# A change to a kernel

A Trainium2 kernel in raw Bass for eight cores. Each change is traced through the code before it is run; then its result is given, and at the end why.

## The inputs

From the reference program:

~~~python
kernel_name = 'mk_seq_preln_d1_jaxref_2048_32a997'
def setup_inputs(seed: int = 0):
    np.random.seed(seed)
    _w = jnp.asarray
    def _L0_attn_setup():
        import jax, jax.numpy as jnp
        import numpy as np
        D_MODEL = 2048
        D_INNER = 4096
        LN_EPS = 1e-05
        key = jax.random.key(seed)
        k1, k2, k3, k4 = jax.random.split(key, 4)
        B, S = (2, 4096)
        x = jax.random.normal(k1, (B, S, D_MODEL), dtype=jnp.float32)
        gamma = jnp.ones((D_MODEL,), dtype=jnp.float32)
        beta = jnp.zeros((D_MODEL,), dtype=jnp.float32)
        W_in = jax.random.normal(k2, (2 * D_INNER, D_MODEL), dtype=jnp.float32) * 0.02
        W_out = jax.random.normal(k3, (D_MODEL, D_INNER), dtype=jnp.float32) * 0.02
        dt_min, dt_max = (0.001, 0.1)
        dt = jax.random.uniform(k4, (D_INNER,), dtype=jnp.float32) * (dt_max - dt_min) + dt_min
        return {'x': x, 'gamma': gamma, 'beta': beta, 'W_in': W_in, 'W_out': W_out, 'dt': dt}
    _L0_attn_in = _L0_attn_setup()
    def _L0_ffn_setup():
        import jax, jax.numpy as jnp
        import numpy as np
        DIM = 2048
        HID = 5632
        ZERO_POINT = 128.0
        def _qlinear(x, wq, scale):
            W = (wq.astype(jnp.float32) - ZERO_POINT) * scale[:, None]
            return jnp.einsum('bsd,hd->bsh', x, W)
        key = jax.random.key(seed)
        ks = jax.random.split(key, 7)
        B, S = (4, 2048)
        sg = jax.random.uniform(ks[1], (HID,)) * (0.02 / np.sqrt(DIM)) + 0.0001
        su = jax.random.uniform(ks[3], (HID,)) * (0.02 / np.sqrt(DIM)) + 0.0001
        sd = jax.random.uniform(ks[5], (DIM,)) * (0.02 / np.sqrt(HID)) + 0.0001
        return {'x': jax.random.normal(ks[0], (B, S, DIM), dtype=jnp.float32), 'wq_gate': jax.random.randint(ks[2], (HID, DIM), 0, 256, dtype=jnp.int32), 's_gate': sg, 'wq_up': jax.random.randint(ks[4], (HID, DIM), 0, 256, dtype=jnp.int32), 's_up': su, 'wq_down': jax.random.randint(ks[6], (DIM, HID), 0, 256, dtype=jnp.int32), 's_down': sd}
    _L0_ffn_in = _L0_ffn_setup()
    _d = {
        "L0_attn_x": _L0_attn_in["x"],
        "L0_attn_gamma": _L0_attn_in["gamma"],
        "L0_attn_beta": _L0_attn_in["beta"],
        "L0_attn_W_in": _L0_attn_in["W_in"],
        "L0_attn_W_out": _L0_attn_in["W_out"],
        "L0_attn_dt": _L0_attn_in["dt"],
        "L0_ffn_wq_gate": _L0_ffn_in["wq_gate"],
        "L0_ffn_s_gate": _L0_ffn_in["s_gate"],
        "L0_ffn_wq_up": _L0_ffn_in["wq_up"],
        "L0_ffn_s_up": _L0_ffn_in["s_up"],
        "L0_ffn_wq_down": _L0_ffn_in["wq_down"],
        "L0_ffn_s_down": _L0_ffn_in["s_down"],
    }
    _x0 = _d["L0_attn_x"]
    _d["L0_attn_x"] = jax.random.normal(jax.random.fold_in(jax.random.key(seed), 1), (4, 8192, 2048), dtype=_x0.dtype)
    del _x0
    return _d
~~~

## The kernel

This version passes the check below. Parts that the changes do not touch are left out, as marked.

~~~python
import contextlib
import numpy as np
import concourse.bass as bass
import concourse.mybir as mybir
from concourse.bass_utils import run_bass_kernel_spmd
from concourse.alu_op_type import AluOpType as OP
F32 = mybir.dt.float32
BF16 = mybir.dt.bfloat16
F16 = mybir.dt.float16
I32 = mybir.dt.int32
AF = mybir.ActivationFunctionType
AX = mybir.AxisListType.X
NCORES = 8
TPC = 4096
NB = 4
T = 1024
HT = 512
D = 2048
ND = 16
NE = 16
NM = 8
NGU = 22
EPS = 1e-5
GROUPS = []
for _b in range(NB):
    for _p in range(2):
        GROUPS += [("in", _b, _p, _i) for _i in range(NE)]
        GROUPS += [("out", _b, _p, _i) for _i in range(NM)]
for _b in range(NB):
    for _p in range(2):
        GROUPS += [("gu", _b, _p, _i) for _i in range(NGU)]
        GROUPS += [("dn", _b, _p, _i) for _i in range(NM)]
NG = len(GROUPS)
KIND = [g[0] for g in GROUPS]
PH2 = [g[0] in ("gu", "dn") for g in GROUPS]
KC = [11 if g[0] == "dn" else 8 for g in GROUPS]
def ordinals(kinds):
    out, count = [], 0
    for k in KIND:
# ... lines 40 to 42 left out
IN_NO = ordinals(("in",))
GU_NO = ordinals(("gu",))
R_NO = ordinals(("out", "dn"))
STAGE_NO = ordinals(())
_s = -1
for _n, _g in enumerate(GROUPS):
    if _g[3] == 0 and _g[0] in ("in", "gu"):
        _s += 1
    STAGE_NO[_n] = _s
RING = 21504
def ring_place(n):
    kind, b, pt, i = GROUPS[n]
# ... lines 55 to 59 left out
    if kind == "gu":
# ... lines 61 to 64 left out
LO = [ring_place(n)[0] for n in range(NG)]
PLACE = [ring_place(n)[1] for n in range(NG)]
HI = [LO[n] + 7 * KC[n] * 128 for n in range(NG)]
FLIP = [GROUPS[n][0] == "gu" and GROUPS[n][2] == 1 for n in range(NG)]
# ... lines 69 to 71 left out
    over = [m for m in range(max(0, n - 6), n) if LO[m] < hi and lo < HI[m]]
    return over[-1] if over else -1
FREE = [freed_by(n, slab_at(n, 0), slab_at(n, 0) + 4 * KC[n] * 128) for n in range(NG)]
FREE_S = [freed_by(n, slab_at(n, 4), slab_at(n, 4) + 3 * KC[n] * 128) for n in range(NG)]
W_COUNT = []
_c = [0] * 8
for _n in range(NG):
    _c[PLACE[_n]] += 1
    W_COUNT.append(16 * _c[PLACE[_n]])
LATE = [FREE[n] >= 0 and FREE[n] == n - 2 for n in range(NG)]
R_BUF, R_USE, R_PRIOR = [], [], []
_users = [[], [], []]
for _n in range(NG):
    _k = GROUPS[_n][3] % (3 if KIND[_n] == "out" else 2)
    R_BUF.append(_k)
    R_USE.append(len(_users[_k]))
    R_PRIOR.append(_users[_k][-1] if _users[_k] else -1)
    if KIND[_n] in ("out", "dn"):
        _users[_k].append(_n)
def pass_at(n):
    kind, b, pt, i = GROUPS[n]
    if kind == "out" and i == 0:
        kind, i = "in", NE
    if kind == "in":
        if b < NB - 1:
            return ("x", b + 1, i) if pt == 1 else None
        return ("f" if pt == 1 else "m", 0, i)
# ... lines 99 to 104 stand in the diff
    xt_in = nc.dram_tensor("xt", [NB, ND, 128, T], F32, kind="ExternalInput")
    winq = nc.dram_tensor("winq", [32, 128, 4096], F32, kind="ExternalInput")
    woutq = nc.dram_tensor("woutq", [2, NM, 128, 4096], F32, kind="ExternalInput")
    wguq = nc.dram_tensor("wguq", [44, 128, 4096], I32, kind="ExternalInput")
    wdnq = nc.dram_tensor("wdnq", [2, NM, 128, 5632], I32, kind="ExternalInput")
    cst_in = nc.dram_tensor("cst", [128, 136], F32, kind="ExternalInput")
    idm_in = nc.dram_tensor("idm", [128, 128], F32, kind="ExternalInput")
    dtr_in = nc.dram_tensor("dtr", [4096], F32, kind="ExternalInput")
    out_hbm = nc.dram_tensor("out", [NB, ND, 128, T], F32, kind="ExternalOutput")
    xs = nc.dram_tensor("xs", [NB, ND, 128, T], F32, kind="Internal")
    xa_s = nc.dram_tensor("xa_s", [NB, 4, 128, 4096], BF16, kind="Internal")
    xf_s = nc.dram_tensor("xf_s", [NB, 4, 128, 4096], F16, kind="Internal")
    wout_s = nc.dram_tensor("wout_s", [2, NM, 128, 4096], BF16, kind="Internal")
    wdn_s = nc.dram_tensor("wdn_s", [2, NM, 128, 5632], F16, kind="Internal")
    row1_s = nc.dram_tensor("row1_s", [NB, 5, T], F32, kind="Internal")
    row2_s = nc.dram_tensor("row2_s", [NB, 2, T], F32, kind="Internal")
    with contextlib.ExitStack() as st:
        def sb(name, shape, dt):
            return st.enter_context(nc.sbuf_tensor(name, shape, dt))
        X = sb("X", [128, 7 * 8 * HT], BF16)
        H = sb("H", [128, 7 * 11 * HT], BF16)
        ring = sb("ring", [128, RING], BF16)
        e12 = sb("e12", [128, 2048], F32)
        e3 = sb("e3", [128, HT], F32)
        rr = sb("rr", [128, 4096], F32)
        ch0 = sb("ch0", [128, T], F32)
# ... lines 131 to 141 left out
        bank_a = [st.enter_context(nc.psum_tensor(f"pa{i}", [128, HT], F32)) for i in range(3)]
        bank_b = [st.enter_context(nc.psum_tensor(f"pb{i}", [128, HT], F32)) for i in range(2)]
        bank_c = [st.enter_context(nc.psum_tensor(f"pc{i}", [128, HT], F32)) for i in range(2)]
        bank_s = st.enter_context(nc.psum_tensor("ps", [128, HT], F32))
        sems = []
        def sem(name):
            s = st.enter_context(nc.semaphore("s_" + name))
            sems.append(s)
            return s
        s_p = [None] + [sem(f"p{k}") for k in range(1, 8)]
        s_lnst = sem("lnst")
        s_e1, s_e2, s_e3 = sem("e1"), sem("e2"), sem("e3")
        s_g1, s_sz, s_sg, s_sil = sem("g1"), sem("sz"), sem("sg"), sem("sil")
        s_sqr, s_aff, s_rt1, s_rt2, s_dtexp, s_x0, s_rowe = (sem("sqr"), sem("aff"), sem("rt1"), sem("rt2"),
                                                             sem("dtexp"), sem("x0"), sem("rowe"))
        s_tr = sem("tr")
        s_c11, s_c12, s_c22, s_ss, s_sub = sem("c11"), sem("c12"), sem("c22"), sem("ss"), sem("sub128")
        s_t, s_h, s_ht, s_h1 = sem("t"), sem("h"), sem("ht"), sem("h1")
        s_re12, s_re3, s_r21 = sem("re12"), sem("re3"), sem("r21")
        s_xt, s_bn, s_step, s_v1, s_v2, s_cols, s_cols2 = (sem("xt"), sem("bn"), sem("step"), sem("v1"), sem("v2"),
                                                           sem("cols"), sem("cols2"))
        s_dtmin, s_dtw, s_py = sem("dtmin"), sem("dtw"), sem("py")
        s_d, s_xm, s_sx, s_sq2, s_xn2, s_pre = sem("d"), sem("xm"), sem("sx"), sem("sq2"), sem("xn2"), sem("pre")
        s_zc, s_gc, s_rmu = sem("zc"), sem("gc"), sem("rmu")
        s_w = [sem(f"w{i}") for i in range(8)]
        s_wb = [None, None, None, sem("wb3"), sem("wb4")]
# ... lines 168 to 177 stand in the diff
        s_pch = [sem(f"pch{i}") for i in range(4)]
        gam, bet, sdc = cst[:, 0:16], cst[:, 16:32], cst[:, 32:48]
        sgc, suc = cst[:, 48:92], cst[:, 92:136]
        def hf(lo, hi):
            return H[:, 2 * lo:2 * hi].bitcast(F32)
        z, sz = hf(14336, 15360), hf(15360, 16384)
        g, sg = hf(16384, 17408), hf(17408, 18432)
        z1, z2 = hf(14336, 14848), hf(14848, 15360)
        sz1, sz2 = hf(15360, 15872), hf(15872, 16384)
        g1, g2 = hf(16384, 16896), hf(16896, 17408)
        ch1 = hf(18688, 19712)
        r1p = hf(16384, 17408)
# ... lines 190 to 201 stand in the diff
            if b == 0:
                return rr[:, 3072 + (k % 2) * HT:3072 + (k % 2 + 1) * HT].bitcast(F16)
            return H[:, 31744 + (k % 2) * 1024:31744 + (k % 2 + 1) * 1024].bitcast(F16)
        def sum_bufs(b):
            return (ch1, ch0[:, :]) if b == 0 else (hf(15872, 16896), ch1)
        def pass_no(kind, b):
            if kind == "x":
                return b - 1
            return 3 + 2 * b + (kind == "f")
        def store_no(kind, b):
            return b - 1 if kind == "x" else 3 + b
# ... lines 213 to 220 left out
        def x_part(ph2, pos, lo, hi):
            v = X[:, pos * 4096 + lo * HT: pos * 4096 + hi * HT]
            return v.bitcast(F16) if ph2 else v
        def h_part(kc, pos, lo, hi):
            return H[:, (pos * kc + lo) * HT:(pos * kc + hi) * HT]
        def h_pair(kc, q, c):
            both = H[:, 2 * q * kc * HT:(2 * q + 2) * kc * HT]
            return both.rearrange("p (h c t) -> p h c t", h=2, c=kc)[:, :, c, :]
        def x_pair(c):
            both = X[:, 2 * (c // 8) * 4096:(2 * (c // 8) + 2) * 4096]
            return both.rearrange("p (h c t) -> p h c t", h=2, c=8)[:, :, c % 8, :]
        def halves(v):
            return v.rearrange("p (h t) -> p h t", h=2)
        def r_of(n):
            return R_BUF[n]
        def wait_fetched(E, n):
# ... lines 237 to 244 stand in the diff
            q = k // 8
            v = t[b, 2 * q:2 * q + 2].rearrange("h p (c t) -> c p h t", c=8)
            return v[k % 8]
        def load_room(E, n):
            if FREE[n] >= 0:
                E.wait_ge(s_p[3], FREE[n] + 1)
                E.wait_ge(s_p[4], FREE[n] + 1)
        def bank_a_room(E, m):
            if KIND[m] == "in":
                E.wait_ge(s_g1, IN_NO[m] + 1)
            elif KIND[m] == "gu":
                E.wait_ge(s_h1, GU_NO[m] + 1)
            else:
                E.wait_ge(s_r21, R_NO[m] + 1)
# ... lines 259 to 267 left out
        def d_count(kind, b):
            return ND * pass_no(kind, b)
        def h_total(n):
            kc, s = KC[n], STAGE_NO[n]
# ... lines 272 to 278 left out
        def tensor_program(E):
            def chain(n, p, bank, k, pos, start, early=None, last=None):
                kc, kind = KC[n], KIND[n]
                lo, hi = (0, kc) if early is None else ((0, kc - 1) if early else (kc - 1, kc))
                for c in range(lo, hi):
                    if last is not None and c == kc - 1:
                        E.wait_ge(*last)
                    if kind == "in" or kind == "gu":
                        mv = x_part(kind == "gu", pos, c, c + 1)
# ... lines 288 to 295 left out
            def consumer(n):
                return KIND[n] in ("out", "dn")
            def fresh_x(n):
                kind, b, pt, i = GROUPS[n]
                return i == 0 and pt == 0 and kind in ("in", "gu")
            def p1(n):
# ... lines 302 to 310 left out
                elif fresh_x(n):
                    E.wait_ge(s_xq[0], 16 * xround(n))
                if i == 0 and consumer(n):
                    s = STAGE_NO[n]
                    E.wait_ge(s_h, h_raw(s) + (8 if kind == "out" else 22))
                chain(n, 1, bank_a[n % 3], 0, 0, True)
            def p2(n, early=None):
# ... lines 318 to 324 left out
                elif fresh_x(n):
                    E.wait_ge(s_xq[2], 16 * xround(n))
                if GROUPS[n][3] == 0 and consumer(n):
                    E.wait_ge(s_h, h_raw(STAGE_NO[n] + 1) - (1 if KIND[n] == "out" else 2))
                    last = (s_h, h_raw(STAGE_NO[n] + 1))
# ... lines 330 to 367 left out
            def token_sums(b):
                E.wait_ge(s_sq2, ND * b + ND)
                for j in range(16):
                    src = sum_bufs(b)[j // 8]
                    mm = E.matmul(bank_s[:, j:j + 1], src[:, (j % 8) * 128:(j % 8 + 1) * 128], ones[:, :],
                                  start=True, stop=True)
                mm.then_inc(s_lnst, 1)
# ... lines 375 to 385 left out
            for n in range(NG):
# ... lines 387 to 392 left out
                if kind == "gu" and pt == 0 and b < NB - 1:
# ... lines 394 to 411 left out
                elif i == 1 and kind == "out":
# ... lines 413 to 417 left out
                elif i == 0 and n == 0:
# ... lines 419 to 426 left out
                elif kind in ("out", "dn"):
# ... lines 428 to 442 left out
                    if n + 1 < NG:
# ... lines 444 to 454 left out
        _k = 0
        for _m in range(NG):
            if KIND[_m] == "gu":
                _k += 1
                SUB_A[_m] = SUB_B[_m] = _k
            elif KIND[_m] == "dn":
                _k += 2
                SUB_A[_m], SUB_B[_m] = _k - 1, _k
        def vector_program(E):
# ... lines 464 to 469 left out
            def prep_first(n):
                if KIND[n] == "gu":
                    E.wait_ge(s_w[PLACE[n]], W_COUNT[n])
                    E.tensor_single_scalar(slabs(n, 0, 4), slabs(n, 0, 4), -128.0, OP.add).then_inc(s_sub, 1)
                elif KIND[n] == "dn":
                    E.wait_ge(s_w[PLACE[n]], W_COUNT[n])
                    E.tensor_single_scalar(slab(n, 0), slab(n, 0), -128.0, OP.add).then_inc(s_sub, 1)
            def prep_rest(n):
                if KIND[n] == "dn":
# ... lines 479 to 506 left out
            def first_stats(b, part):
# ... lines 508 to 510 left out
                elif part == 1:
# ... lines 512 to 514 left out
                elif part == 2:
# ... lines 516 to 523 left out
                elif part == 3:
# ... lines 525 to 536 left out
            def second_stats(b, part):
                m2, c3 = mvb[:, 0:8], nt[:, 16:24]
                if part == 0:
                    E.wait_ge(s_lnst, b + 1)
# ... lines 541 to 550 left out
                elif part == 1:
# ... lines 552 to 558 left out
            def piece(v, hh):
                settle()
                for j in range(2):
                    step(E.bn_stats(bnb[:, 6 * (2 * hh + j):6 * (2 * hh + j + 1)], v[:, j * HT:(j + 1) * HT]))
# ... lines 563 to 565 left out
            def x_sum(r, j):
# ... lines 567 to 574 left out
                elif j == 1:
# ... lines 576 to 579 left out
                elif j == 2:
# ... lines 581 to 586 left out
            def h_sums(n, s, i):
                kc = 8 if KIND[n] == "in" else 11
# ... lines 589 to 591 left out
                if KIND[n] == "in":
# ... lines 593 to 599 left out
                if c == 7 and KIND[n] == "gu" and GROUPS[n][1] < NB - 1:
                    nb = GROUPS[n][1] + 1
                    if GROUPS[n][2] == 0:
                        E.wait_ge(s_lnst, nb + 1)
                    else:
                        E.wait_ge(s_xst[0], 16 * (8 * store_no("f", nb) + 8))
                        E.wait_ge(s_xst[1], 16 * (8 * store_no("f", nb) + 8))
                E.tensor_tensor(hp(5, c), hp(3, c), hp(4, c), OP.subtract).then_inc(s_ht, 1)
                E.tensor_tensor(hp(1, c), hp(3, c), hp(1, c), OP.subtract).then_inc(s_ht, 1)
                E.wait_ge(s_ht, base + kc + 3 * c + 1)
                E.tensor_tensor(hp(6, c), hp(2, c), hp(5, c), OP.subtract).then_inc(s_ht, 1)
            def last_quarter(n):
                lo, b_c = e12_of(n) + HT, bank_c[n % 2]
                E.wait_ge(s_p[3], n + 1)
                E.wait_ge(s_e2, n + 1)
# ... lines 615 to 620 stand in the diff
                    E.wait_ge(s_re12, R_NO[n] + 1)
                    if KIND[n] == "out":
                        E.tensor_tensor(v, b_c[:, :], v, OP.add).then_inc(s_c12, 1)
                    else:
                        m = GROUPS[n][3]
                        E.scalar_tensor_tensor(v, b_c[:, :], sdc[:, m:m + 1], v, OP.mult, OP.add).then_inc(s_c12, 1)
            def gate_in(n):
                kind, b, pt, i = GROUPS[n]
                k = IN_NO[n]
                E.wait_ge(s_sg, k + 1)
                E.tensor_tensor(sg, g, sg, OP.mult).then_inc(s_t, 1)
                E.wait_ge(s_sz, k + 1)
                E.tensor_tensor(sz, z, sz, OP.mult).then_inc(s_t, 1)
                E.wait_ge(s_t, 2 * k + 2)
                e = pt * NE + i
                E.scalar_tensor_tensor(h_pair(8, i // 8, i % 8), halves(sz), dtw[:, e:e + 1], halves(sg),
                                       OP.mult, OP.mult).then_inc(s_h, 1)
                h_sums(n, STAGE_NO[n], i)
            def gate_gu(n):
# ... lines 640 to 642 left out
                E.wait_ge(s_sil, GU_NO[n] + 1)
                E.wait_ge(s_p[4], n + 1)
                E.scalar_tensor_tensor(h_part(11, 2 * q, c, c + 1), bank_a[n % 3][:, :], suc[:, t:t + 1], gu_s1,
                                       OP.mult, OP.mult).then_inc(s_h1, 1)
                E.wait_ge(s_h1, GU_NO[n] + 1)
                E.sem_inc(s_h, 1)
                E.scalar_tensor_tensor(h_part(11, 2 * q + 1, c, c + 1), e3[:, :], suc[:, t:t + 1], gu_s2,
                                       OP.mult, OP.mult).then_inc(s_h, 1)
                h_sums(n, STAGE_NO[n], i)
            def first_quarter(n):
                lo, b_b = e12_of(n), bank_b[n % 2]
                E.wait_ge(s_p[2], n + 1)
# ... lines 655 to 661 stand in the diff
                                    OP.add).then_inc(s_c11, 1)
                    return
                kind, b, pt, m = GROUPS[n]
                v = R[r_of(n)][:, 0:HT]
                wait_fetched(E, n)
                if kind == "dn" and pt == 0:
                    E.wait_ge(s_rmu, NM * b + m + 1)
                if kind == "out":
                    E.tensor_tensor(v, b_b[:, :], v, OP.add).then_inc(s_c11, 1)
                else:
                    E.scalar_tensor_tensor(v, b_b[:, :], sdc[:, m:m + 1], v, OP.mult, OP.add).then_inc(s_c11, 1)
            def second_row(n):
                b_c = bank_c[n % 2]
                E.wait_ge(s_p[5], n + 1)
                if KIND[n] in ("in", "gu"):
                    E.wait_ge(s_e3, n + 1)
                    E.tensor_tensor(g2 if KIND[n] == "in" else e3[:, :], b_c[:, :], e3[:, :],
# ... lines 679 to 681 left out
                v = R[r_of(n)][:, 1536:2048]
# ... lines 683 to 686 left out
            def add_e12(n):
                lo = e12_of(n)
                v = R[r_of(n)][:, 0:1024]
                E.wait_ge(s_e2, n + 1)
                E.wait_ge(s_c11, n + 1)
                E.tensor_tensor(v, v, e12[:, lo:lo + 1024], OP.add).then_inc(s_re12, 1)
            def add_e3(n):
                v = R[r_of(n)][:, 1536:2048]
# ... lines 695 to 697 left out
            def add_c21(n):
                kind, b, pt, m = GROUPS[n]
                v = R[r_of(n)][:, 1024:1536]
# ... lines 701 to 706 left out
            def run_pass(n):
                kind, b, k = pass_at(n)
                if kind == "m":
                    SX, SQ = sum_bufs(b)
                    if k >= 1:
                        v = pass_buf("m", b, k - 1)
                        E.wait_ge(s_sqr, ND * b + k)
                        if k == 1:
                            E.tensor_copy(SQ, v).then_inc(s_sq2, 1)
                        else:
                            E.wait_ge(s_sq2, ND * b + k - 1)
                            E.tensor_tensor(SQ, SQ, v, OP.add).then_inc(s_sq2, 1)
                    if k == ND:
                        return
# ... lines 721 to 727 stand in the diff
                        E.tensor_copy(SX, v).then_inc(s_sx, 1)
                    else:
                        E.wait_ge(s_sx, ND * b + k)
                        E.tensor_tensor(SX, SX, v, OP.add).then_inc(s_sx, 1)
                    return
                if k == ND:
                    return
# ... lines 735 to 741 stand in the diff
                    E.tensor_tensor(v, v, tab[1], OP.mult).then_inc(s_xm, 1)
                    return
                if b == 0 and k < 2:
                    wait_kept(E, n - k - 1)
                E.wait_ge(s_xst[k % 2], 16 * (8 * store_no("f", b) + k // 2))
                E.tensor_tensor(stage_buf("f", b, k), v, tab[1], OP.mult).then_inc(s_xn2, 1)
            def prescale(n):
                kind, b, pt, i = GROUPS[n]
                if i == 0:
                    E.wait_ge(s_r1p, 16 * (b + 1))
                wait_fetched(E, n)
                v = R[r_of(n)]
                E.tensor_tensor(v[:, 0:1024], v[:, 0:1024], r1p, OP.mult)
                E.tensor_tensor(v[:, 1024:2048], v[:, 1024:2048], r1p, OP.mult).then_inc(s_pre, 1)
                E.wait_ge(s_pre, NM * b + i + 1)
            def unshift(n):
# ... lines 758 to 761 left out
                v = R[r_of(n)]
                E.tensor_tensor(v[:, 0:1024], v[:, 0:1024], ch0[:, :], OP.subtract)
                E.tensor_tensor(v[:, 1024:2048], v[:, 1024:2048], ch0[:, :], OP.subtract).then_inc(s_rmu, 1)
            def tile_stats(tt):
                E.wait_ge(s_ptile[tt % 3], 16 * (tt // 3 + 1))
                tile = X[:, 16384 + (tt % 3) * 4096:16384 + (tt % 3 + 1) * 4096].bitcast(F32)
                piece(tile[:, 0:1024], 0)
                piece(tile[:, 1024:2048], 1)
# ... lines 770 to 775 left out
            E.tensor_reduce(dtw[:, 32:33], rr[:, :], AX, OP.min).then_inc(s_dtmin, 1)
# ... lines 777 to 779 left out
            step(E.tensor_reduce(dtw[:, 33:34], rr[:, :], AX, OP.add))
# ... lines 781 to 791 left out
            for k in range(ND):
                v = hf(k * 1024, (k + 1) * 1024)
                E.wait_ge(s_pch[k // 4], 64)
                E.tensor_tensor(v, v, tab[0], OP.subtract).then_inc(s_py, 1)
                E.wait_ge(s_py, 2 * k + 1)
                E.tensor_tensor(v, v, tab[1], OP.mult).then_inc(s_py, 1)
# ... lines 798 to 803 left out
            for n in range(NG):
                kind, b, pt, i = GROUPS[n]
                m = n - 1
                late = n + 1 < NG and LATE[n + 1]
                if m >= 0:
                    last_quarter(m)
                if n + 1 < NG and not late:
                    prep_first(n + 1)
                    prep_rest(n + 1)
                if m >= 0 and KIND[m] == "in":
                    gate_in(m)
                if m >= 0 and KIND[m] == "gu":
# ... lines 816 to 820 left out
                if kind == "dn" and pt == 0:
                    unshift(n)
                if kind in ("out", "dn") and i == 0:
                    if kind == "dn" or pt == 1:
                        wait_fetched(E, n)
                    if kind == "dn" and pt == 0:
                        E.wait_ge(s_rmu, NM * b + 1)
                    second_row(n)
                first_quarter(n)
                if kind in ("in", "gu"):
# ... lines 831 to 837 left out
                elif kind == "out":
                    if i > 0:
                        second_row(n)
                    add_e12(n)
                    add_e3(n)
                    add_c21(n)
                else:
                    add_e12(n)
                    if i > 0:
                        second_row(n)
                    add_e3(n)
                    if late:
                        prep_first(n + 1)
# ... lines 851 to 858 stand in the diff
                    E.sem_inc(s_bn, 1)
                if kind == "out" and pt == 0 and b + 1 < NB and i < 5:
                    first_stats(b + 1, i)
                if kind == "out" and pt == 0 and b + 1 == NB and 2 <= i < 5:
                    second_stats(0, i - 2)
                if kind == "gu" and pt == 0 and b + 1 < NB and 17 <= i < 20:
                    second_stats(b + 1, i - 17)
                if pt == 1 and i in X_SUM_AT and (kind == "out" or (kind == "dn" and b + 1 < NB)):
                    for j in X_SUM_AT[i]:
                        x_sum(b + 1 if kind == "out" else b + 5, j)
            last_quarter(NG - 1)
        def scalar_program(E):
            def lift_e1(n):
                lo = e12_of(n)
                E.wait_ge(s_p[1], n + 1)
                if n >= 2:
                    if KIND[n - 2] in ("in", "gu"):
                        E.wait_ge(s_c12, n - 1)
                    else:
                        E.wait_ge(s_re12, R_NO[n - 2] + 1)
                lift(n, e12[:, lo:lo + HT], GROUPS[n][3], s_e1)
            def lift_e2(n):
                lo = e12_of(n) + HT
                E.wait_ge(s_p[6], n + 1)
                lift(n, e12[:, lo:lo + HT], GROUPS[n][3], s_e2)
            def lift_e3(n):
                E.wait_ge(s_p[7], n + 1)
                if n >= 1:
                    if KIND[n - 1] == "in":
                        E.wait_ge(s_c22, n)
                    elif KIND[n - 1] == "gu":
                        E.wait_ge(s_h, h_raw(STAGE_NO[n - 1]) + 2 * GROUPS[n - 1][3] + 2)
                    else:
                        E.wait_ge(s_re3, R_NO[n - 1] + 1)
                lift(n, e3[:, :], GROUPS[n][3] + 8, s_e3)
            def lift(n, dst, col, done):
                if KIND[n] == "dn":
                    E.activation(dst, bank_a[n % 3][:, :], AF.Identity, scale=sdc[:, col:col + 1]).then_inc(done, 1)
                else:
                    E.activation(dst, bank_a[n % 3][:, :], AF.Identity).then_inc(done, 1)
# ... lines 899 to 908 left out
            E.activation(rr[:, :], rr[:, :], AF.Exp, scale=-1.0, bias=dtw[:, 32:33]).then_inc(s_dtexp, 1)
# ... lines 910 to 915 left out
            for k in range(ND):
# ... lines 917 to 920 left out
            def affine(n, b, k):
                E.wait_ge(s_xm, ND * (b - 1) + k + 1)
# ... lines 923 to 927 left out
                E.activation(stage_buf("x", b, k), pass_buf("x", b, k), AF.Identity, scale=gam[:, k:k + 1],
                             bias=bet[:, k:k + 1]).then_inc(s_aff, 1)
            def square(b, k):
                v = pass_buf("m", b, k)
                E.wait_ge(s_sx, ND * b + k + 1)
                E.activation(v, v, AF.Square).then_inc(s_sqr, 1)
            for n in range(NG):
                kind, b, pt, i = GROUPS[n]
                m = n - 1
                if m >= 0 and KIND[m] == "in":
                    k = IN_NO[m]
# ... lines 939 to 944 left out
                if m >= 0 and KIND[m] == "gu":
                    t = GROUPS[m][2] * NGU + GROUPS[m][3]
                    E.wait_ge(s_c12, m + 1)
                    if GROUPS[m][3] >= 1:
                        E.wait_ge(s_h, h_raw(STAGE_NO[m]) + 2 * GROUPS[m][3])
# ... lines 950 to 952 left out
                if step is not None and step[2] >= 1:
                    if step[0] == "x":
                        affine(n, step[1], step[2] - 1)
                    elif step[0] == "m":
                        square(step[1], step[2] - 1)
                lift_e3(n)
                if n + 1 < NG:
                    lift_e1(n + 1)
                if kind == "in":
                    E.wait_ge(s_p[4], n + 1)
                    if IN_NO[n] >= 1:
                        E.wait_ge(s_h, IN_NO[n])
# ... lines 965 to 978 left out
                    if i == 5:
                        rows_out(True, 0)
                if kind == "gu" and pt == 0 and b + 1 < NB:
                    if i == 17:
                        E.wait_ge(s_v2, b + 2)
                        E.activation(nt[:, 24:32], nt[:, 16:24], AF.Sqrt).then_inc(s_rt2, 1)
                    if i == 20:
                        rows_out(True, b + 1)
        def gpsimd_program(E):
            def load(n):
                kind, b, pt, i = GROUPS[n]
# ... lines 990 to 1012 stand in the diff
                    E.wait_ge(s_g1, k + 1)
                    E.tensor_scalar(g, g, 15.0, -15.0, OP.min, OP.max).then_inc(s_gc, 1)
                    E.wait_ge(s_c12, m + 1)
                    E.tensor_scalar(sz2, z2, 15.0, -15.0, OP.min, OP.max).then_inc(s_zc, 1)
                if kind == "in":
                    E.wait_ge(s_c11, n + 1)
                    if IN_NO[n] >= 1:
                        E.wait_ge(s_h, IN_NO[n])
                    E.tensor_scalar(sz1, z1, 15.0, -15.0, OP.min, OP.max).then_inc(s_zc, 1)
        def sync_program(E):
            def keep(n):
                kind, b, pt, i = GROUPS[n]
                E.wait_ge(s_c12, n + 1)
# ... lines 1026 to 1032 stand in the diff
                    wait_kept(E, R_PRIOR[n])
                src = xt_in if kind == "out" and pt == 0 else xs
                E.dma_start(R[r_of(n)].rearrange("p (h t) -> p h t", h=2), xs_pair(src, b, i)).then_inc(s_rl[r_of(n)], 16)
            def load(n):
# ... lines 1037 to 1051 stand in the diff
                dst = (row2_s if second else row1_s)[b].rearrange("k (t p) -> (k t) p", p=128)
                E.dma_start(dst, rowst[0:16 if second else 40, :]).then_inc(s_row, 16)
            def table(kind, b):
                E.wait_ge(s_row, 16 * (row_no(kind == "f", b) + 1))
                if kind == "x":
                    E.dma_start(tab[0], row1_s[b, 0].partition_broadcast(128)).then_inc(s_tab, 16)
                    E.dma_start(tab[1], row1_s[b, 1].partition_broadcast(128)).then_inc(s_tab, 16)
                elif kind == "m":
                    E.dma_start(tab[0], row1_s[b, 3].partition_broadcast(128)).then_inc(s_tab, 16)
                else:
                    E.dma_start(tab[0], row2_s[b, 0].partition_broadcast(128)).then_inc(s_tab, 16)
                    E.dma_start(tab[1], row2_s[b, 1].partition_broadcast(128)).then_inc(s_tab, 16)
            def tile(tt):
                if tt >= 3:
                    E.wait_ge(s_bn, 2 * (tt - 2))
                dst = X[:, 16384 + (tt % 3) * 4096:16384 + (tt % 3 + 1) * 4096].bitcast(F32)
                E.dma_start(dst, x_in[tt * 128:(tt + 1) * 128, :]).then_inc(s_ptile[tt % 3], 16)
            for tt in range(3):
                tile(tt)
            E.dma_start(rr[:, :], dtr_in[:].partition_broadcast(128)).then_inc(s_dtin, 16)
            E.dma_start(dtw[:, 0:32], dtr_in[:].rearrange("(j p) -> p j", p=128),
                        allow_slow_non_contiguous=True).then_inc(s_dtcol, 16)
            for tt in range(3, 8):
                tile(tt)
            E.dma_start(cst[:, :], cst_in[:, :]).then_inc(s_cst, 16)
            E.dma_start(idm[:, :], idm_in[:, :]).then_inc(s_cst, 16)
            for k in range(ND):
                E.dma_start(hf(k * 1024, (k + 1) * 1024), xt_in[0, k]).then_inc(s_pch[k // 4], 16)
            spread(False, 0)
            E.wait_ge(s_dtw, 1)
            table("x", 0)
            E.wait_ge(s_xt, 4)
# ... lines 1084 to 1094 stand in the diff
                        E.wait_ge(s_sq2, ND * b + k)
                        chunk(kind, b, k + 1)
                    return
                if kind == "x":
                    E.wait_ge(s_aff, ND * (b - 1) + k)
                    dst = xa_s
                else:
# ... lines 1102 to 1109 stand in the diff
                if (kind, b) == ("f", 0):
                    E.wait_ge(s_lnst, 1)
# ... lines 1112 to 1119 stand in the diff
                m = n - 1
                for q in range(n, min(n + 4, NG)):
                    if FREE[q] == n - 1 and KIND[q] in ("out", "dn"):
                        load(q)
# ... lines 1124 to 1135 stand in the diff
                            E.wait_ge(s_bn, 16 + NE * (b + 1))
                        else:
                            E.wait_ge(s_sx, ND)
                            E.wait_ge(s_sq2, ND - 1)
                        E.wait_ge(s_t, 2 * IN_NO[m] + 1)
                        E.dma_start(r1p, row1_s[b, 2].partition_broadcast(128)).then_inc(s_r1p, 16)
                    else:
                        E.wait_ge(s_xm if b + 1 < NB else s_xn2, ND * (b + 1) if b + 1 < NB else ND)
                    fetch(n)
                if pass_at(n) is not None:
                    run_pass(n)
                if kind == "out":
                    if i == 0:
                        if pt == 0 and b + 1 == NB:
                            E.wait_ge(s_sq2, ND)
# ... lines 1151 to 1155 left out
                        E.wait_ge(s_h, h_raw(STAGE_NO[n] + 1))
                    if i + 2 < NM:
                        fetch(n + 2)
                if kind == "dn" and i + 1 < NM:
                    if i == 0:
                        E.wait_ge(s_sil, GU_NO[n])
                        E.wait_ge(s_h, h_raw(STAGE_NO[n] + 1))
                    fetch(n + 1)
                if kind in ("out", "dn"):
                    if i in X_LOAD_AT and pt == 1 and (kind == "out" or b + 1 < NB):
                        r = b + 1 if kind == "out" else b + 5
                        q = X_LOAD_AT[i]
                        if q == 0:
                            E.wait_ge(s_p[3], n)
                            E.wait_ge(s_p[4], n)
                        u = 8 * (store_no("x", r) if r < NB else store_no("f", r - NB)) + (4 if q < 2 else 8)
                        E.wait_ge(s_xst[0], 16 * u)
                        E.wait_ge(s_xst[1], 16 * u)
                        if r < NB:
# ... lines 1175 to 1182 stand in the diff
                        else:
                            spread(True, 0)
                if kind == "gu":
                    if i == 19 and pt == 0:
                        if b > 0:
                            E.wait_ge(s_rmu, NM * b)
                        if b + 1 < NB:
                            E.wait_ge(s_sq2, ND * (b + 2))
                        E.dma_start(ch0[:, :], row1_s[b, 4].partition_broadcast(128)).then_inc(s_mr, 16)
                    if i == 20:
                        if pt == 0 and b + 1 < NB:
                            E.wait_ge(s_sq2, ND * (b + 2))
                        if pt == 1 and b + 1 < NB:
                            E.wait_ge(s_xn2, ND * (b + 2))
# ... lines 1197 to 1199 left out
            keep(NG - 1)
            wait_kept(E, NG - 2)
            wait_kept(E, NG - 1)
# ... lines 1203 to 1225 left out
def quads(r0, r1, kc):
    n = r0.shape[0]
    a = r0.reshape(n, 128, 2, kc, 128).transpose(0, 2, 4, 3, 1)
# ... lines 1229 to 1231 left out
def _host_prep(inputs):
# ... lines 1233 to 1245 left out
    wo = Wout.reshape(2, NM, 128, 2, 2048)
    woutq = np.stack([quads(np.ascontiguousarray(wo[0, :, :, p]), np.ascontiguousarray(wo[1, :, :, p]), 8)
                      for p in range(2)])
    wguq = quads(wq_g.reshape(44, 128, D), wq_u.reshape(44, 128, D), 8)
    wd = wq_d.reshape(2, NM, 128, 2, 2816)
    wdnq = np.stack([quads(np.ascontiguousarray(wd[0, :, :, p]), np.ascontiguousarray(wd[1, :, :, p]), 11)
                     for p in range(2)])
    def cols_of(v, k):
        return v.reshape(k, 128).T
    cst = np.ascontiguousarray(np.concatenate([cols_of(gamma, 16), cols_of(beta, 16), cols_of(s_d, 16),
                                               cols_of(s_g, 44), cols_of(s_u, 44)], axis=1))
    shared = dict(winq=winq, woutq=woutq, wguq=wguq, wdnq=wdnq, cst=cst, dtr=np.ascontiguousarray(dt),
                  idm=np.eye(128, dtype=np.float32))
    in_maps = []
    for c in range(NCORES):
# ... lines 1261 to 1263 left out
        m["xt"] = np.ascontiguousarray(xc.reshape(NB, T, ND, 128).transpose(0, 2, 3, 1))
# ... lines 1265 to 1272 left out
~~~

## The check

Each version is built for the chip and then run in the instruction-level simulator with its race detector on. The run must end, and the outputs must be finite and agree with the reference within bounds. A version can fail by a data race, a semaphore race, a deadlock, NaN or inf, wrong values, a read of memory that it has not written, or a refusal by the build. The simulator fills memory that was never written with NaN and refuses most reads of bytes that still belong to an earlier tile.

## Change 1, to the kernel above

~~~diff
--- before.py
+++ after.py
@@ -99,6 +99,20 @@
     if kind == "gu" and b < NB - 1 and i <= ND:
         return ("f" if pt == 1 else "m", b + 1, i)
     return None
+PASSES = [("x", 1), ("x", 2), ("x", 3)] + [(_k, _b) for _b in range(NB) for _k in ("m", "f")]
+def depth(kind, b):
+    return 2 if kind != "x" and b > 0 else 3
+def place_of(kind, b, k):
+    if (kind, b) == ("m", 0) and k == ND - 1:
+        return 1
+    return k % depth(kind, b)
+CH_COUNT = {}
+_c = [0] * 3
+for _kind, _b in PASSES:
+    for _k in range(ND):
+        _p = place_of(_kind, _b, _k)
+        _c[_p] += 1
+        CH_COUNT[_kind, _b, _k] = 16 * _c[_p]
 def build_program():
     nc = bass.Bass("TRN2", target_bir_lowering=False)
     x_in = nc.dram_tensor("x", [TPC, D], F32, kind="ExternalInput")
@@ -168,10 +182,11 @@
         s_dc = [sem(f"dc{i}") for i in range(4)]
         s_rl = [sem(f"rl{i}") for i in range(3)]
         s_rst = [sem(f"rst{i}") for i in range(3)]
-        s_ch = [sem(f"ch{i}") for i in range(2)]
+        s_ch = [sem(f"ch{i}") for i in range(3)]
         s_xst = [sem(f"xst{i}") for i in range(2)]
         s_xq = [sem(f"xq{i}") for i in range(4)]
-        s_nat = sem("nat")
+        s_nat = [sem(f"nat{i}") for i in range(2)]
+        s_rq, s_rsthalf = sem("rq"), sem("rsthalf")
         s_row, s_tab, s_r1p, s_mr = sem("row"), sem("tab"), sem("r1p"), sem("mr")
         s_cst, s_dtin, s_dtcol = sem("cst"), sem("dtin"), sem("dtcol")
         s_ptile = [sem(f"ptile{i}") for i in range(3)]
@@ -190,12 +205,13 @@
         R = [rr[:, 0:2048], rr[:, 2048:4096], hf(14336, 16384)]
         gu_g, gu_g1, gu_g2 = rr[:, 2048:3072], rr[:, 2048:2560], rr[:, 2560:3072]
         gu_s, gu_s1, gu_s2 = rr[:, 3072:4096], rr[:, 3072:3584], rr[:, 3584:4096]
-        nat = rr[:, 0:1024]
+        nat = [rr[:, 0:1024], rr[:, 1024:2048]]
         tab = [rr[:, 0:1024], rr[:, 1024:2048]]
         def pass_buf(kind, b, k):
+            j = place_of(kind, b, k)
             if kind == "m":
-                return [tab[1], rr[:, 2048:3072]][k % 2] if b == 0 else [ch0[:, :], tab[1]][k % 2]
-            return [ch0[:, :], ch1][k % 2]
+                return [tab[1], rr[:, 2048:3072], rr[:, 3072:4096]][j] if b == 0 else [ch0[:, :], tab[1]][j]
+            return [ch0[:, :], ch1, rr[:, 2048:3072]][j]
         def stage_buf(kind, b, k):
             if kind == "x":
                 return rr[:, 3072 + (k % 2) * HT:3072 + (k % 2 + 1) * HT].bitcast(BF16)
@@ -237,8 +253,12 @@
             E.wait_ge(s_rl[R_BUF[n]], 16 * (R_USE[n] + 1))
         def wait_kept(E, n):
             E.wait_ge(s_rst[R_BUF[n]], 16 * (R_USE[n] + 1))
+            if before_gu(n):
+                E.wait_ge(s_rsthalf, 16 * (STAGE_NO[n] - 6))
         def e12_of(n):
             return (n % 2) * 1024
+        def before_gu(n):
+            return n + 1 < NG and KIND[n] != "gu" and KIND[n + 1] == "gu"
         def xs_pair(t, b, m):
             return t[b].rearrange("(h m) p t -> m p h t", h=2)[m]
         def quad_pair(t, b, k):
@@ -615,6 +635,8 @@
                 if KIND[n] == "in":
                     E.tensor_tensor(z2, b_c[:, :], e12[:, lo:lo + HT], OP.add).then_inc(s_c12, 1)
                 elif KIND[n] == "gu":
+                    if GROUPS[n][3] == 0:
+                        wait_kept(E, n - 1)
                     E.tensor_tensor(gu_g2, b_c[:, :], e12[:, lo:lo + HT], OP.add).then_inc(s_c12, 1)
                 else:
                     v = R[r_of(n)][:, HT:1024]
@@ -655,7 +677,7 @@
                 if KIND[n] in ("in", "gu"):
                     E.wait_ge(s_e1, n + 1)
                     if KIND[n] == "gu" and GROUPS[n][3] == 0:
-                        wait_kept(E, n - 1)
+                        E.wait_ge(s_rq, 16 * (STAGE_NO[n] - 7))
                     if KIND[n] == "in" and GROUPS[n][3] == 0 and n > 0:
                         wait_kept(E, n - 3)
                     E.tensor_tensor(z1 if KIND[n] == "in" else gu_g1, b_b[:, :], e12[:, lo:lo + HT],
@@ -721,7 +743,7 @@
                     v = pass_buf("m", b, k)
                     if k == 0:
                         E.wait_ge(s_tab, tab_count("m", b))
-                    E.wait_ge(s_ch[k % 2], 16 * (8 * pass_no("m", b) + k // 2 + 1))
+                    E.wait_ge(s_ch[place_of("m", b, k)], CH_COUNT["m", b, k])
                     E.tensor_tensor(v, v, tab[0], OP.subtract).then_inc(s_d, 1)
                     E.wait_ge(s_d, d_count("m", b) + k + 1)
                     if k == 0:
@@ -735,7 +757,7 @@
                 v = pass_buf(kind, b, k)
                 if k == 0:
                     E.wait_ge(s_tab, tab_count(kind, b))
-                E.wait_ge(s_ch[k % 2], 16 * (8 * pass_no(kind, b) + k // 2 + 1))
+                E.wait_ge(s_ch[place_of(kind, b, k)], CH_COUNT[kind, b, k])
                 E.tensor_tensor(v, v, tab[0], OP.subtract).then_inc(s_d, 1)
                 E.wait_ge(s_d, d_count(kind, b) + k + 1)
                 if kind == "x":
@@ -851,8 +873,8 @@
                         prep_rest(n + 1)
                     add_c21(n)
                 if kind == "in" and pt == 0 and b + 1 < NB:
-                    E.wait_ge(s_nat, 16 * (NE * b + i + 1))
-                    piece(nat, i % 2)
+                    E.wait_ge(s_nat[i % 2], 16 * (NM * b + i // 2 + 1))
+                    piece(nat[i % 2], i % 2)
                     if i % 2 == 1:
                         gather(i // 2)
                     settle()
@@ -990,23 +1012,27 @@
                 load_room(E, n)
                 src = winq[pt * NE + i] if kind == "in" else wguq[pt * NGU + i]
                 E.dma_start(slabs(n, 0, 4), src).then_inc(s_w[PLACE[n]], 16)
-            def narrow(j):
-                if j >= 4:
-                    E.wait_ge(s_dc[j % 4], 16 * (j // 4))
+            def narrow(t):
+                j, q = t // 4, t % 4
+                if j >= 1:
+                    E.wait_ge(s_dc[q], 16 * j)
                 if j < 16:
-                    E.dma_start(wout_s[j // 8, j % 8], woutq[j // 8, j % 8]).then_inc(s_dc[j % 4], 16)
-                else:
-                    E.dma_start(wdn_s[j // 8 - 2, j % 8], wdnq[j // 8 - 2, j % 8]).then_inc(s_dc[j % 4], 16)
+                    E.dma_start(wout_s[j // 8, j % 8, :, q * 1024:(q + 1) * 1024],
+                                woutq[j // 8, j % 8, :, q * 1024:(q + 1) * 1024]).then_inc(s_dc[q], 16)
+                else:
+                    E.dma_start(wdn_s[j // 8 - 2, j % 8, :, q * 1408:(q + 1) * 1408],
+                                wdnq[j // 8 - 2, j % 8, :, q * 1408:(q + 1) * 1408]).then_inc(s_dc[q], 16)
             for n in range(NG):
                 kind, b, pt, i = GROUPS[n]
                 m = n - 1
                 for q in range(n, min(n + 4, NG)):
                     if FREE[q] == n - 1 and KIND[q] in ("in", "gu"):
                         load(q)
-                if kind == "in" and b == 0 and i % 2 == 0:
-                    narrow(8 * pt + i // 2)
-                if kind == "in" and b > 0 and IN_NO[n] % 6 == 4:
-                    narrow(16 + (IN_NO[n] - 34) // 6)
+                if kind == "in" and b == 0:
+                    narrow(2 * IN_NO[n])
+                    narrow(2 * IN_NO[n] + 1)
+                if kind == "in" and b > 0 and IN_NO[n] % 3 != 1:
+                    narrow(64 + 2 * ((IN_NO[n] - 32) // 3) + ((IN_NO[n] - 32) % 3) // 2)
                 if m >= 0 and KIND[m] == "in":
                     k = IN_NO[m]
                     E.wait_ge(s_c22, m + 1)
@@ -1026,7 +1052,17 @@
                 E.wait_ge(s_r21, R_NO[n] + 1)
                 E.wait_ge(s_re3, R_NO[n] + 1)
                 dst = out_hbm if kind == "dn" and pt == 1 else xs
+                if before_gu(n):
+                    E.wait_ge(s_rq, 16 * (STAGE_NO[n] - 6))
+                    E.dma_start(xs_pair(dst, b, i)[:, 0, HT:T], R[r_of(n)][:, HT:T]).then_inc(s_rsthalf, 16)
+                    E.dma_start(xs_pair(dst, b, i)[:, 1, :], R[r_of(n)][:, T:2 * T]).then_inc(s_rst[r_of(n)], 16)
+                    return
                 E.dma_start(xs_pair(dst, b, i), R[r_of(n)].rearrange("p (h t) -> p h t", h=2)).then_inc(s_rst[r_of(n)], 16)
+            def keep_first(n):
+                kind, b, pt, i = GROUPS[n]
+                dst = out_hbm if kind == "dn" and pt == 1 else xs
+                E.wait_ge(s_re12, R_NO[n] + 1)
+                E.dma_start(xs_pair(dst, b, i)[:, 0, 0:HT], R[r_of(n)][:, 0:HT]).then_inc(s_rq, 16)
             def fetch(n):
                 kind, b, pt, i = GROUPS[n]
                 if R_PRIOR[n] >= 0:
@@ -1037,15 +1073,19 @@
                 kind, b, pt, i = GROUPS[n]
                 load_room(E, n)
                 j = (0 if kind == "out" else 16) + 8 * pt + i
-                E.wait_ge(s_dc[j % 4], 16 * (j // 4 + 1))
+                E.wait_ge(s_dc[0], 16 * (j + 1))
                 if kind == "out":
+                    for q in range(1, 4):
+                        E.wait_ge(s_dc[q], 16 * (j + 1))
                     E.dma_start(slabs(n, 0, 4), wout_s[pt, i]).then_inc(s_w[PLACE[n]], 16)
                 else:
                     E.dma_start(slab(n, 0), wdn_s[pt, i, :, 0:1408]).then_inc(s_w[PLACE[n]], 16)
+                    for q in range(1, 4):
+                        E.wait_ge(s_dc[q], 16 * (j + 1))
                     E.dma_start(slabs(n, 1, 3), wdn_s[pt, i, :, 1408:5632]).then_inc(s_wb[PLACE[n]], 16)
             def chunk(kind, b, k):
                 src = xt_in if kind == "x" else xs
-                E.dma_start(pass_buf(kind, b, k), src[b, k]).then_inc(s_ch[k % 2], 16)
+                E.dma_start(pass_buf(kind, b, k), src[b, k]).then_inc(s_ch[place_of(kind, b, k)], 16)
             def spread(second, b):
                 j = row_no(second, b)
                 E.wait_ge(s_rowe, j + 1)
@@ -1084,11 +1124,20 @@
             def run_pass(n):
                 kind, b, k = pass_at(n)
                 if k == 0:
-                    if (kind, b) == ("m", 0):
+                    if depth(kind, b) == 3:
                         wait_kept(E, n - 1)
-                        chunk(kind, b, 1)
+                        if kind == "m":
+                            chunk(kind, b, 1)
+                        chunk(kind, b, 2)
                     if kind == "f" and b > 0:
                         chunk(kind, b, 1)
+                    return
+                if (kind, b) == ("m", 0):
+                    E.wait_ge(s_sq2, k)
+                    if k < ND - 3:
+                        chunk(kind, b, k + 2)
+                    elif k == ND - 2:
+                        chunk(kind, b, ND - 1)
                     return
                 if kind == "m":
                     if 1 <= k < ND - 1:
@@ -1102,8 +1151,11 @@
                     E.wait_ge(s_xn2, ND * b + k)
                     dst = xf_s
                 E.dma_start(quad_pair(dst, b, k - 1), halves(stage_buf(kind, b, k - 1))).then_inc(s_xst[(k - 1) % 2], 16)
-                if k + 1 < ND:
-                    chunk(kind, b, k + 1)
+                if k + depth(kind, b) - 1 < ND:
+                    chunk(kind, b, k + depth(kind, b) - 1)
+            def natural(b, j):
+                r0 = b * T + (j // 2) * 128
+                E.dma_start(nat[j % 2], x_in[r0:r0 + 128, (j % 2) * 1024:(j % 2 + 1) * 1024]).then_inc(s_nat[j % 2], 16)
             def open_pass(n):
                 kind, b, k = pass_at(n)
                 wait_kept(E, n - 2)
@@ -1112,8 +1164,9 @@
                 if kind == "f" and b > 0:
                     E.wait_ge(s_rmu, NM * b)
                 table(kind, b)
-                chunk(kind, b, 0)
-                if kind == "x" or (kind == "f" and b == 0) or (kind == "m" and b > 0):
+                if (kind, b) != ("f", 0):
+                    chunk(kind, b, 0)
+                if kind == "x" or (kind == "m" and b > 0):
                     chunk(kind, b, 1)
             for n in range(NG):
                 kind, b, pt, i = GROUPS[n]
@@ -1124,12 +1177,12 @@
                 if m >= 0 and KIND[m] in ("out", "dn"):
                     keep(m)
                 if kind == "in" and pt == 0 and b + 1 < NB:
-                    if i == 0 and b > 0:
-                        wait_kept(E, n - 2)
-                    if i > 0:
+                    if n == 0:
+                        natural(1, 0)
+                        natural(1, 1)
+                    if 0 < i < NE - 1:
                         E.wait_ge(s_bn, 16 + NE * b + i)
-                    r0 = (b + 1) * T + (i // 2) * 128
-                    E.dma_start(nat, x_in[r0:r0 + 128, (i % 2) * 1024:(i % 2 + 1) * 1024]).then_inc(s_nat, 16)
+                        natural(b + 1, i + 1)
                 if kind == "out" and i == 0:
                     if pt == 0:
                         if b + 1 < NB:
@@ -1175,8 +1228,18 @@
                             E.dma_start(x_part(False, q, 0, 8), xa_s[r, q]).then_inc(s_xq[q], 16)
                         else:
                             E.dma_start(x_part(True, q, 0, 8), xf_s[r - NB, q]).then_inc(s_xq[q], 16)
+                    if before_gu(n):
+                        keep_first(n)
                     if i == NM - 1 and n + 1 < NG and pass_at(n + 1) is not None:
                         open_pass(n + 1)
+                    if kind == "out" and pt == 1 and i == NM - 1 and b + 2 < NB:
+                        wait_kept(E, n - 1)
+                        natural(b + 2, 0)
+                        natural(b + 2, 1)
+                    if kind == "out" and i == 4 and pt == 0 and b + 1 == NB:
+                        E.wait_ge(s_lnst, 1)
+                        chunk("f", 0, 0)
+                        chunk("f", 0, 1)
                     if kind == "out" and i == 6 and pt == 0:
                         if b + 1 < NB:
                             spread(False, b + 1)
~~~

### Trace

1. The hunks in order.
- `PASSES`, `depth`, `place_of`, `CH_COUNT`: chunk buffers of the passes become two or three deep, with absolute counts per buffer.
- Semaphores: `s_ch` grows to 3, `s_nat` to 2; `s_rq` and `s_rsthalf` are new.
- `nat` gets a second half, `rr[:, 1024:2048]`; `pass_buf` gains `rr[:, 2048:3072]` and `rr[:, 3072:4096]`.
- `wait_kept` and `before_gu`: the last consumer group before a gu stage has a split store.
- `last_quarter`, `first_quarter`: gu group 0 waits `s_rq` first, the full `wait_kept` later.
- `run_pass` (vector) waits `CH_COUNT`; the `piece` line takes the two `nat` buffers.
- `narrow(t)`: each weight conversion is cut in quarters on `s_dc[q]`; the issue points change.
- `keep`, `keep_first`, sync `load`, `chunk`, sync `run_pass`, `natural`, `open_pass` and the sync main loop follow those.

2. `nat` at the start. At n = 0 sync issues `natural(1, 0)` and `natural(1, 1)`; the second writes the bytes of `tab[1]`, which the prologue multiplies by in `E.tensor_tensor(v, v, tab[1], OP.mult).then_inc(s_py, 1)`. Is that ordered? Sync passes `E.wait_ge(s_xt, 4)` beforehand. The increments of `s_xt` are in left-out lines, so this one is not decided by the printed code; no fault is shown.

3. `nat` in steady state. For i = 1 sync waits `s_bn >= 16 + 16*b + 1`, so piece 0 is done, then loads j = 2 into `nat[0]`. For i = 14 it waits for piece 13 and loads j = 15 into `nat[1]`. Vector waits `16 * (NM * b + i // 2 + 1)`: for b = 0, i = 15 that is 128, the eighth transfer on `s_nat[1]`. For b = 1 the first two loads are issued at out pt 1, i = 7, after `wait_kept(E, n - 1)`, which is i = 6, buffer 6 % 3 = 0, exactly `rr[:, 0:2048]`. Closed.

4. The x pass. `open_pass` loads chunks 0 and 1 into `ch0` and `ch1`. At k = 0 `wait_kept(E, n - 1)` names out i = 7, buffer 1 = `rr[:, 2048:4096]`, and chunk 2 goes there. At k = 1 sync waits `s_aff >= 16*(b-1) + 1` and loads chunk 3 into place 0, whose reader was affine 0. At k = 13 chunk 15 goes to place 0, reader affine 12, done. Places hold 6, 5 and 5 chunks; `CH_COUNT` runs over passes in the order x1, x2, x3, m0, f0, m1, f1 and so on to m3, f3, which is the order `pass_at` gives. Closed.

5. `narrow` in b = 0. `IN_NO` is the zero-based ordinal, as `E.wait_ge(s_g1, IN_NO[m] + 1)` uses it. `narrow(2 * IN_NO[n])` and `narrow(2 * IN_NO[n] + 1)` for 0..31 give t = 0..63, so j = 0..15 and q = 0..3, each once. Before t it waits `s_dc[q] >= 16*j`, so one transfer per semaphore is in flight. After t = 63 every `s_dc[q]` ends at 256. Closed for the wout part.

6. `narrow` in b > 0. The lines are:
`if kind == "in" and b > 0 and IN_NO[n] % 3 != 1:`
`narrow(64 + 2 * ((IN_NO[n] - 32) // 3) + ((IN_NO[n] - 32) % 3) // 2)`
Do the 64 selected groups give t = 64..127 once each? By hand:
- IN_NO 32: 32 % 3 = 2, taken. Offset 0: t = 64 + 0 + 0 = 64.
- IN_NO 33: 33 % 3 = 0, taken. Offset 1: t = 64 + 0 + (1 // 2) = 64.
- IN_NO 34: 34 % 3 = 1, skipped. This is offset 2, the only one with `% 3 // 2` equal to 1.
- IN_NO 35 and 36: offsets 3 and 4, t = 66 and 66. IN_NO 37 is skipped.
- Middle, IN_NO 80 and 81: offsets 48 and 49, t = 96 and 96.
- Last, IN_NO 125 and 126: offsets 93 and 94, t = 126 and 126. IN_NO 127 is skipped.
So only even t are issued, each twice. q is 0 or 2; quarters 1 and 3 of every `wdn_s` slab are never written.

7. The repeat at IN_NO 33. Both calls of `narrow(64)` have j = 16, q = 0, and both wait `E.wait_ge(s_dc[q], 16 * j)`, that is 256, which t = 60 already supplied. Both write `wdn_s[0, 0, :, 0:1408]`. Does something else order the first transfer's end before the second's issue? The first one's completion raises `s_dc[0]` to 272. Waits of 272 or more on `s_dc[0]` are in sync's `load` for dn groups (`16 * (j + 1)` with j = 16 and up), in the later gu/dn stages, and in `narrow` from `narrow(68)` at IN_NO 38 on, which is also later. Sync's out loads wait for at most 256. The other waits printed for the GpSimd queue (`s_g1`, `s_c12`, `s_c11`, `s_h`, and `load_room`'s `s_p`) follow compute and not this transfer; `load`'s line 990 stands before the hunk and concerns weight loads. Nothing orders the two writes. Does the shared GpSimd queue order them? The Trainium skill's DMA page states that two DMAs through the same engine and queue are not ordered in their writes, and that only the full completion count is an ordering. So two DRAM writes to the same bytes stand unordered.

8. The later consequences. `s_dc[0]` gets 32 for each slab's quarter. `s_dc[1]` and `s_dc[3]` stay at 256, while sync's first dn `load` waits `for q in range(1, 4): E.wait_ge(s_dc[q], 16 * (j + 1))`, 272 at j = 16. That wait is never met: a certain hang, but only when the first dn load is issued, in the gu stage of the second half. Group 49 (b = 1, pt 0, i = 1) lies far ahead of that.

9. The split store, briefly. For the last out group, n = 191, the stage number is 7, so `16 * (STAGE_NO[n] - 6)` is 16. Gu group 0 has stage 8 and waits `16 * (8 - 7)` = 16 on `s_rq`. `keep_first` waits `s_re12`, after which columns 0:512 of that buffer are final for `out`. The counts agree; R of i = 7 is buffer 1, which holds `gu_g1` at 2048:2560, the first 512 columns. Closed.

10. The m pass of b = 0. `place_of` sends k = 15 to place 1. At k = 12 chunk 14 goes to place 2, at k = 13 nothing, at k = 14 chunk 15 goes to place 1 after `s_sq2 >= 14`, so square 13 (place 1) has been consumed. Closed.

11. Weighing. Two faults share one cause, the mismatch between the `% 3 != 1` condition and the `// 2` index. The unordered double write of `wdn_s[0, 0, :, 0:1408]` at IN_NO 33 exists on every schedule, since no wait separates the two transfers, and is met in the second block. The starved waits on `s_dc[1]` hang the kernel much later, and would be the first failure only if the detector took the two transfers of one queue as ordered. The doubled increments on `s_dc[0]` come after the write conflict too. The forecast is a data race in DRAM.

Verdict before the run: it fails with a data race (chance of passing: 2 in 100).

### Result

The version failed with a data race.

~~~text
RaceCondition: Single-core race (core 0)
WRITE(wdn_s) without proper synchronization with prior op WRITE(wdn_s) that updates s_dc0 to 272, but this WRITE only waited on s_dc0 >= 256. Both are SDMA packets (numbered per (queue, engine) ring, over the whole run, in the order their producers registered them): prior is packets on SWDGE queue 0 (qPoolDynamic) engines 0,1,2,3,4,5,6,7,8,9,10,11,12,13,14,15 (#99 on engine 0); current is packets on SWDGE queue 0 (qPoolDynamic) engines 0,1,2,3,4,5,6,7,8,9,10,11,12,13,14,15 (#101 on engine 0): same ring (engine 0), but no packet from #99 up to (not including) #101 carries DMB or WB, and a bit o [cut]
Prior Instruction I-53171 :  PL DMACopy out=[dt.float16@wdn_s_set:[[5632, 128], [1, 1408]]] in=[dt.int32@wdnq_set:[[5632, 128], [1, 1408]]] queue=qPoolDynamic mode=Copy oob_is_err=True cce_op=AluOpType.bypass single_packet=False ant_dge_precooked=False  update:S[s_dc0]+=16
Current Instruction I-53179 :  PL DMACopy out=[dt.float16@wdn_s_set:[[5632, 128], [1, 1408]]] in=[dt.int32@wdnq_set:[[5632, 128], [1, 1408]]] queue=qPoolDynamic mode=Copy oob_is_err=True cce_op=AluOpType.bypass single_packet=False ant_dge_precooked=False  update:S[s_dc0]+=16
~~~

## Trying a fix

Steps 6 and 7 found it: I-53171 and I-53179 are both `narrow(64)`, the first raising `s_dc0` to 272, the second waiting for 256. The message is cut after #101. Each index 64..127 must occur once; dropping `// 2` keeps the issue groups and restores odd quarters.

~~~diff
--- before.py
+++ after.py
@@ -1033,5 +1033,5 @@
                     narrow(2 * IN_NO[n] + 1)
                 if kind == "in" and b > 0 and IN_NO[n] % 3 != 1:
-                    narrow(64 + 2 * ((IN_NO[n] - 32) // 3) + ((IN_NO[n] - 32) % 3) // 2)
+                    narrow(64 + 2 * ((IN_NO[n] - 32) // 3) + (IN_NO[n] - 32) % 3)
                 if m >= 0 and KIND[m] == "in":
                     k = IN_NO[m]
~~~

The selected offsets have remainders 0 and 1, so the calls are 64, 65, 66, 67 up to 126, 127, each once. Every `s_dc[q]` ends at 512, each transfer waits for its predecessor on that semaphore, and the dn loads' waits up to 512 can be met. The new risk is a fault after the second block that the early stop hid, in the split store or the three-deep passes; their printed counts close, so passing is likely. Chance of passing: 88 in 100.

The patched version passed the check.

The pass confirms that each quarter of the `wdn_s` slabs is now issued once and that the dn loads' waits on `s_dc[1]` to `s_dc[3]` can be met. It is a cure: the index changes, no wait is added, and nothing of the change is given up. The three-deep passes and the split store passed with it, but no run tested them alone. The patched version was not run on a chip.

## Why change 1 failed

The deciding rule is in the Trainium skill's DMA page: one queue does not order two writes, and a wait on the full completion count does. Before the change each `narrow(j)` wrote a whole slab of its own, so no bytes of `wdn_s` were written twice and no such wait was needed.

A chip would be harmed. The two writes carry the same bytes, so that overlap alone may be harmless. But `s_dc[1]` and `s_dc[3]` stay at 256 while the first dn `load` waits for 272, so the kernel hangs (not run).

The trace in hindsight. The forecast was right. Steps 6 and 7 decided it, and both hold on the point that matters. Step 7 has two slips in its account of the GpSimd queue: line 990 is `load_room(E, n)`, the first line inside the hunk and not before it, and its list of waits leaves out `E.wait_ge(s_c22, m + 1)`, a semaphore that the transfer does not raise either. The result settles that the detector does not take one SWDGE queue as an order of two writes, which step 11 left open. The hang of step 8 was never reached in the failing version; the patched version lacks it, since every quarter is issued. Step 2 rested on left-out lines for `s_xt`; the patched version keeps that access and passes the simulator.

To carry over. When work is respread over loop trips by a modulo guard plus a divided index, enumerate one full period of the trips that the guard lets through and check that each index is issued exactly once. Guard and index may count from different origins, as they still do in the patched line, but the remainders that the guard leaves must then be worked out from the index's origin: here they are 0 and 1, and `// 2` turns both into 0.
